# Edge loop rescheduled: segment sums one slot later on the tensor engine, products and columns ahead of accumulation on the vector engine, warm-up matmuls removed

A Trainium2 kernel in raw Bass, reviewed for correctness before it was run.

## The reference

~~~python
import numpy as np
import jax
import jax.numpy as jnp
def _softmax(x, axis=-1):
    return jax.nn.softmax(x, axis=axis)
def _gelu(x):
    return jax.nn.gelu(x, approximate=True)
def _silu(x):
    return jax.nn.silu(x)
def _sigmoid(x):
    return jax.nn.sigmoid(x)
def _layernorm(x, axis=-1, eps=1e-05):
    m = jnp.mean(x, axis=axis, keepdims=True)
    v = jnp.var(x, axis=axis, keepdims=True)
    return (x - m) / jnp.sqrt(v + eps)
def _scatter_add(tgt, idx, src, axis=0):
    return tgt.at[idx].add(src)
def _segment_sum(src, seg, n):
    return jax.ops.segment_sum(src, seg, n)
kernel_name = 'mk_gnn_preln_d1_gnn_r8_450712'
def setup_inputs(seed: int=0):
    np.random.seed(seed)
    _w = jnp.asarray
    def _rec_inputs():
        import jax
        import jax.numpy as jnp
        _gk = jax.random.key(seed)
        x = -0.000202 + 1 * jax.random.normal(jax.random.fold_in(_gk, 1), (12500, 128), jnp.float32)
        src = jax.random.randint(jax.random.fold_in(_gk, 2), (200000,), 0, 12500, jnp.int32)
        dst = jnp.minimum((12500 * jax.random.uniform(jax.random.fold_in(_gk, 3), (200000,)) ** 2.0).astype(jnp.int32), 99999)
        _o = jnp.argsort(dst, stable=True)
        src = src[_o]
        dst = dst[_o]
        edge_attr_4 = -0.0005303 + 1.00001 * jax.random.normal(jax.random.fold_in(_gk, 12), (200000, 4), jnp.float32)
        edge_weight = jax.random.uniform(jax.random.fold_in(_gk, 13), (200000,), jnp.float32, 0.0, 5.99999)
        node_vec1 = jax.random.uniform(jax.random.fold_in(_gk, 14), (12500, 1), jnp.float32, 0.0, 1)
        return (x, src, dst, edge_attr_4, edge_weight, node_vec1)
    x, src, dst, edge_attr_4, edge_weight, node_vec1 = _rec_inputs()
    def _L0_gnn_setup():
        import jax, jax.numpy as jnp
        import numpy as np
        N_NODES = 6250
        N_EDGES = 62500
        MUL = 32
        NUM_RBF = 8
        CUTOFF = 6.0
        def _forward(node_input, node_attr, edge_sh_attr, edge_scalar_distances, edge_src, edge_dst, sc_ws, sc_wv, lin1_ws, lin1_wv, fc_w1, fc_w2, fc_w3, lin2_ws, lin2_wv, alpha_w):
            N = node_input.shape[0]
            dt = node_input.dtype
            d = edge_scalar_distances[:, None]
            freqs = jnp.arange(1, NUM_RBF + 1, dtype=dt) * (jnp.pi / CUTOFF)
            fd = d * freqs
            small = jnp.abs(fd) < 1e-06
            safe_fd = jnp.where(small, jnp.ones_like(fd), fd)
            rbf = jnp.where(small, jnp.ones_like(fd), jnp.sin(safe_fd) / safe_fd)
            cut = (d <= CUTOFF).astype(dt) * (0.5 * (jnp.cos(jnp.pi * d / CUTOFF) + 1.0))
            rbf = cut * rbf
            h = jax.nn.silu(rbf @ fc_w1 / jnp.sqrt(jnp.asarray(NUM_RBF, dt)))
            h = jax.nn.silu(h @ fc_w2 / jnp.sqrt(jnp.asarray(64.0, dt)))
            weight = h @ fc_w3 / jnp.sqrt(jnp.asarray(64.0, dt))
            w00, w01, w10, w11 = jnp.split(weight, 4, axis=1)
            x_s = node_input[:, :MUL]
            x_v = node_input[:, MUL:].reshape(N, MUL, 3)
            a = node_attr
            def fctp(xs, xv, ws, wv, n_in):
                inv = 1.0 / jnp.sqrt(jnp.asarray(n_in, dt))
                s = xs @ ws * a * inv
                v = jnp.einsum('nim,io->nom', xv, wv) * a[:, :, None] * inv
                return (s, v)
            sc_s, sc_v = fctp(x_s, x_v, sc_ws, sc_wv, MUL)
            l1_s, l1_v = fctp(x_s, x_v, lin1_ws, lin1_wv, MUL)
            gs = l1_s[edge_src]
            gv = l1_v[edge_src]
            sh0 = edge_sh_attr[:, 0:1]
            sh1 = edge_sh_attr[:, 1:4]
            o00 = w00 * gs * sh0
            o01 = w01[:, :, None] * gs[:, :, None] * sh1[:, None, :]
            o10 = w10[:, :, None] * gv * sh0[:, :, None]
            o11 = w11 * (jnp.einsum('ecm,em->ec', gv, sh1) / jnp.sqrt(jnp.asarray(3.0, dt)))
            msg_s = jnp.concatenate([o00, o11], axis=1)
            msg_v = jnp.concatenate([o01, o10], axis=1)
            cnt = jax.ops.segment_sum(jnp.ones((edge_dst.shape[0],), dt), edge_dst, num_segments=N)
            cnt = jnp.clip(cnt, 1.0)[:, None]
            agg_s = jax.ops.segment_sum(msg_s, edge_dst, num_segments=N) / cnt
            agg_v = jax.ops.segment_sum(msg_v, edge_dst, num_segments=N) / cnt[:, :, None]
            inv2 = 1.0 / jnp.sqrt(jnp.asarray(2 * MUL, dt))
            l2_s = agg_s @ lin2_ws * a * inv2
            l2_v = jnp.einsum('nim,io->nom', agg_v, lin2_wv) * a[:, :, None] * inv2
            alpha = jnp.tanh(agg_s @ alpha_w * a * inv2)
            out_s = sc_s + alpha * l2_s
            out_v = sc_v + alpha[:, :, None] * l2_v
            return jnp.concatenate([out_s, out_v.reshape(N, 3 * MUL)], axis=1)
        key = jax.random.key(seed)
        ks = jax.random.split(key, 16)
        f = jnp.float32
        return {'node_input': jax.random.normal(ks[0], (N_NODES, 4 * MUL), dtype=f), 'node_attr': jnp.ones((N_NODES, 1), dtype=f), 'edge_sh_attr': jax.random.normal(ks[1], (N_EDGES, 4), dtype=f), 'edge_scalar_distances': jax.random.uniform(ks[2], (N_EDGES,), dtype=f, minval=0.1, maxval=CUTOFF), 'edge_src': jax.random.randint(ks[3], (N_EDGES,), 0, N_NODES, dtype=jnp.int32), 'edge_dst': jax.random.randint(ks[4], (N_EDGES,), 0, N_NODES, dtype=jnp.int32), 'sc_ws': jax.random.normal(ks[5], (MUL, MUL), dtype=f), 'sc_wv': jax.random.normal(ks[6], (MUL, MUL), dtype=f), 'lin1_ws': jax.random.normal(ks[7], (MUL, MUL), dtype=f), 'lin1_wv': jax.random.normal(ks[8], (MUL, MUL), dtype=f), 'fc_w1': jax.random.normal(ks[9], (NUM_RBF, 64), dtype=f), 'fc_w2': jax.random.normal(ks[10], (64, 64), dtype=f), 'fc_w3': jax.random.normal(ks[11], (64, 4 * MUL), dtype=f), 'lin2_ws': jax.random.normal(ks[12], (2 * MUL, MUL), dtype=f), 'lin2_wv': jax.random.normal(ks[13], (2 * MUL, MUL), dtype=f), 'alpha_w': jax.random.normal(ks[14], (2 * MUL, 1), dtype=f) * 0.1}
    _L0_gnn_all = _L0_gnn_setup()
    _L0_gnn_in = {k: v for k, v in _L0_gnn_all.items() if k in ('sc_ws', 'sc_wv', 'lin1_ws', 'lin1_wv', 'fc_w1', 'fc_w2', 'fc_w3', 'lin2_ws', 'lin2_wv', 'alpha_w')}
    del _L0_gnn_all
    return {'x': x, 'src': src, 'dst': dst, 'edge_attr_4': edge_attr_4, 'edge_weight': edge_weight, 'node_vec1': node_vec1, 'L0_gnn_sc_ws': _L0_gnn_in['sc_ws'], 'L0_gnn_sc_wv': _L0_gnn_in['sc_wv'], 'L0_gnn_lin1_ws': _L0_gnn_in['lin1_ws'], 'L0_gnn_lin1_wv': _L0_gnn_in['lin1_wv'], 'L0_gnn_fc_w1': _L0_gnn_in['fc_w1'], 'L0_gnn_fc_w2': _L0_gnn_in['fc_w2'], 'L0_gnn_fc_w3': _L0_gnn_in['fc_w3'], 'L0_gnn_lin2_ws': _L0_gnn_in['lin2_ws'], 'L0_gnn_lin2_wv': _L0_gnn_in['lin2_wv'], 'L0_gnn_alpha_w': _L0_gnn_in['alpha_w']}
def reference(x, src, dst, edge_attr_4, edge_weight, node_vec1, L0_gnn_sc_ws, L0_gnn_sc_wv, L0_gnn_lin1_ws, L0_gnn_lin1_wv, L0_gnn_fc_w1, L0_gnn_fc_w2, L0_gnn_fc_w3, L0_gnn_lin2_ws, L0_gnn_lin2_wv, L0_gnn_alpha_w):
    import jax
    import jax.numpy as jnp
    def _L0_gnn_ref(node_input, node_attr, edge_sh_attr, edge_scalar_distances, edge_src, edge_dst, sc_ws, sc_wv, lin1_ws, lin1_wv, fc_w1, fc_w2, fc_w3, lin2_ws, lin2_wv, alpha_w):
        import jax, jax.numpy as jnp
        import numpy as np
        N_NODES = 6250
        N_EDGES = 62500
        MUL = 32
        NUM_RBF = 8
        CUTOFF = 6.0
        def _forward(node_input, node_attr, edge_sh_attr, edge_scalar_distances, edge_src, edge_dst, sc_ws, sc_wv, lin1_ws, lin1_wv, fc_w1, fc_w2, fc_w3, lin2_ws, lin2_wv, alpha_w):
            N = node_input.shape[0]
            dt = node_input.dtype
            d = edge_scalar_distances[:, None]
            freqs = jnp.arange(1, NUM_RBF + 1, dtype=dt) * (jnp.pi / CUTOFF)
            fd = d * freqs
            small = jnp.abs(fd) < 1e-06
            safe_fd = jnp.where(small, jnp.ones_like(fd), fd)
            rbf = jnp.where(small, jnp.ones_like(fd), jnp.sin(safe_fd) / safe_fd)
            cut = (d <= CUTOFF).astype(dt) * (0.5 * (jnp.cos(jnp.pi * d / CUTOFF) + 1.0))
            rbf = cut * rbf
            h = jax.nn.silu(rbf @ fc_w1 / jnp.sqrt(jnp.asarray(NUM_RBF, dt)))
            h = jax.nn.silu(h @ fc_w2 / jnp.sqrt(jnp.asarray(64.0, dt)))
            weight = h @ fc_w3 / jnp.sqrt(jnp.asarray(64.0, dt))
            w00, w01, w10, w11 = jnp.split(weight, 4, axis=1)
            x_s = node_input[:, :MUL]
            x_v = node_input[:, MUL:].reshape(N, MUL, 3)
            a = node_attr
            def fctp(xs, xv, ws, wv, n_in):
                inv = 1.0 / jnp.sqrt(jnp.asarray(n_in, dt))
                s = xs @ ws * a * inv
                v = jnp.einsum('nim,io->nom', xv, wv) * a[:, :, None] * inv
                return (s, v)
            sc_s, sc_v = fctp(x_s, x_v, sc_ws, sc_wv, MUL)
            l1_s, l1_v = fctp(x_s, x_v, lin1_ws, lin1_wv, MUL)
            gs = l1_s[edge_src]
            gv = l1_v[edge_src]
            sh0 = edge_sh_attr[:, 0:1]
            sh1 = edge_sh_attr[:, 1:4]
            o00 = w00 * gs * sh0
            o01 = w01[:, :, None] * gs[:, :, None] * sh1[:, None, :]
            o10 = w10[:, :, None] * gv * sh0[:, :, None]
            o11 = w11 * (jnp.einsum('ecm,em->ec', gv, sh1) / jnp.sqrt(jnp.asarray(3.0, dt)))
            msg_s = jnp.concatenate([o00, o11], axis=1)
            msg_v = jnp.concatenate([o01, o10], axis=1)
            cnt = jax.ops.segment_sum(jnp.ones((edge_dst.shape[0],), dt), edge_dst, num_segments=N)
            cnt = jnp.clip(cnt, 1.0)[:, None]
            agg_s = jax.ops.segment_sum(msg_s, edge_dst, num_segments=N) / cnt
            agg_v = jax.ops.segment_sum(msg_v, edge_dst, num_segments=N) / cnt[:, :, None]
            inv2 = 1.0 / jnp.sqrt(jnp.asarray(2 * MUL, dt))
            l2_s = agg_s @ lin2_ws * a * inv2
            l2_v = jnp.einsum('nim,io->nom', agg_v, lin2_wv) * a[:, :, None] * inv2
            alpha = jnp.tanh(agg_s @ alpha_w * a * inv2)
            out_s = sc_s + alpha * l2_s
            out_v = sc_v + alpha[:, :, None] * l2_v
            return jnp.concatenate([out_s, out_v.reshape(N, 3 * MUL)], axis=1)
        return _forward(node_input, node_attr, edge_sh_attr, edge_scalar_distances, edge_src, edge_dst, sc_ws, sc_wv, lin1_ws, lin1_wv, fc_w1, fc_w2, fc_w3, lin2_ws, lin2_wv, alpha_w)
    h = jnp.maximum(_layernorm(x, axis=-1), 0.0)
    x = x + _L0_gnn_ref(h, node_vec1, edge_attr_4, edge_weight, src, dst, L0_gnn_sc_ws, L0_gnn_sc_wv, L0_gnn_lin1_ws, L0_gnn_lin1_wv, L0_gnn_fc_w1, L0_gnn_fc_w2, L0_gnn_fc_w3, L0_gnn_lin2_ws, L0_gnn_lin2_wv, L0_gnn_alpha_w)
    return x
_drawn_inputs = setup_inputs
def setup_inputs(seed=0):
    import zlib
    import numpy as np
    out = dict(_drawn_inputs(seed))
    spreads = {}
    factors = {}
    for name, (base, spread) in spreads.items():
        noise = np.random.default_rng([zlib.crc32(name.encode()), seed]).standard_normal(out[name].shape)
        drawn = base * np.exp(spread * noise) if base else spread * noise
        out[name] = jnp.asarray(drawn.astype(out[name].dtype))
    for name, factor in factors.items():
        out[name] = (out[name] * factor).astype(out[name].dtype)
    return out
~~~

## The kernel before

This version passed the check below.

Parts that the change does not touch are left out, as marked.

~~~python
from contextlib import ExitStack
from dataclasses import dataclass
import numpy as np
import concourse.bass as bass
from concourse import mybir
F32 = mybir.dt.float32
I32 = mybir.dt.int32
ALU = mybir.AluOpType
ACT = mybir.ActivationFunctionType
AX_X = mybir.AxisListType.X
P = 128
NODES, DIM = 12500, 128
EDGES = 200000
MUL, RBF, HID = 32, 8, 64
CUTOFF = 6.0
EPS = 1e-5
TILES = 6
GROUP = TILES * P
SLOTS = 4
QUAD = SLOTS * GROUP
ITERS = EDGES // QUAD
assert EDGES - ITERS * QUAD <= GROUP
SEGS = 16
SEG = QUAD // SEGS
UNIT = 2 * SEG
UNITS = QUAD // (2 * UNIT)
EDGES_PAD = (ITERS + 2) * QUAD
GROUPS = (ITERS + 1) * SLOTS
OFFSET = [u * GROUP for u in range(SLOTS)]
PAIRS = TILES // 2
META = 5 * TILES
HALVES = 2
NEAR = P // HALVES
HALF_GROUP = GROUP // HALVES
assert HALF_GROUP == UNIT == PAIRS * P
NO_NODE = 1 << 20
RING = 3
WARM = 2
NBLK = -(-NODES // P)
NB = 4
STEPS = NBLK // NB
REST = NBLK - STEPS * NB
REST_ROWS = [min(P, NODES - (STEPS * NB + j) * P) for j in range(REST)]
MSG = 8 * MUL
assert REST == 2 and NB == 4
assert STEPS % RING == 0 and (ITERS - 2 - STEPS) % RING == 0 and NB == 2 * REST
COUNT, COLS = MSG, MSG + 1
ALPHA, L2 = 0, 1 + DIM
EARLY = 22
EARLY0 = 42
PLAIN = EARLY0 - 3 - STEPS
TAIL = NBLK - EARLY * NB
PAIR = 2
assert EARLY0 % RING == 0 and PLAIN % RING == 0 and (EARLY - 1) % RING == 0
assert EARLY0 + EARLY == ITERS - 1 and TAIL == 2 * NB + REST
LAST_ROWS = 112
assert PAIRS * LAST_ROWS >= EDGES - ITERS * QUAD and EDGES - ITERS * QUAD <= HALF_GROUP
WINDOW_STEPS = (9, 14, 19)
WIDEST_STEP = 20
SPAN = 4 * CUTOFF
TINY = 2e-5 / SPAN
FAR = 65536.0 / SPAN
ROUND = 1.5 * 2 ** 23
TURN = float(np.nextafter(np.float32(2 * np.pi), np.float32(0)))
@dataclass(frozen=True)
class Turn:
    i: object
    phase: int
    full: object
    def ahead(self, k):
# ... lines 71 to 74 left out
def turn_in(t, first, k):
    start = turn_of(first)
    return Turn(RING * t + first, start.phase, t + start.full).ahead(k)
def at_least(eng, sem, value):
    if not isinstance(value, int) or value > 0:
        eng.wait_ge(sem, value)
def gnn_kernel(nc, x, src, dst, sh, dist, node_vec, sc_ws, sc_wv, lin1_ws, lin1_wv,
               fc_w1, fc_w2, fc_w3, lin2_ws, lin2_wv, alpha_w, out):
    lin_table = nc.dram_tensor("lin_table", [NODES, DIM], F32, kind="Internal").ap()
    near_table = nc.dram_tensor("near_table", [GROUPS * P], F32, kind="Internal").ap()
    skip_table = nc.dram_tensor("skip_table", [NODES, DIM], F32, kind="Internal").ap()
    key_table = nc.dram_tensor("key_table", [GROUPS * GROUP], F32, kind="Internal").ap()
# ... lines 87 to 93 left out
    GB = len(group_blocks())
# ... lines 95 to 106 left out
    with ExitStack() as top:
        def sb(name, shape, dt=F32, ctx=top):
            return ctx.enter_context(nc.sbuf_tensor(name, shape, dt))
# ... lines 110 to 112 left out
        w1 = sb("w1", [P, SEGS // 2, P])
        w2 = sb("w2", [P, P])
        w3 = sb("w3", [P, 2, P])
        w_sc = sb("w_sc", [P, DIM])
        w_lin2 = sb("w_lin2", [P, 2, L2])
# ... lines 118 to 136 left out
        OB = 3
        lin_out = sb("lin_out", [P, OB, NB, DIM])
        lin_stored = [top.enter_context(nc.semaphore(f"lin_stored{b}")) for b in range(OB)]
        with ExitStack() as st:
            def s1(name, shape, dt=F32):
                return sb(name, shape, dt, st)
            def sem(name):
                return st.enter_context(nc.semaphore(name))
            XB, HB = 6, 3
# ... lines 146 to 179 left out
            turns_all = s1("turns_all", [1, 1])
            short_of = s1("short_of", [1, GROUPS - EARLY0 * SLOTS])
            worst = s1("worst", [1, 1])
            missed = s1("missed", [1, 1])
            psT = st.enter_context(nc.psum_tensor("psT", [P, 2, NB * P], F32))
            psN = st.enter_context(nc.psum_tensor("psN", [P, 2, NB, DIM], F32))
            psW = st.enter_context(nc.psum_tensor("psW", [P, 512], F32))
            psA = st.enter_context(nc.psum_tensor("psA", [P, 512], F32))
# ... lines 188 to 205 left out
            AGG = (NBLK + 1) * COLS
            PIECES = STEPS - 3
            WEIGHT_STEPS = STEPS - 5
# ... lines 209 to 213 left out
            with nc.Block() as block:
                @block.sync
                def _(sp):
# ... lines 217 to 228 left out
                    def weights():
# ... lines 230 to 232 left out
                        for half in range(2):
                            rows = slice(half * HID, (half + 1) * HID)
                            yield w2[rows, rows], fc_w2
                            yield w3[rows, half, :], fc_w3
                        yield w_sc_m[0:MUL, 0:MUL], sc_ws
                        yield w_lin2_m[0:HID, 0, 1:1 + MUL], lin2_ws
# ... lines 239 to 382 left out
                def _(dve):
                    def stats(n):
                        if n > 0:
                            dve.wait_ge(x_in[n % XB], 16 * (len(range(n % XB or XB, n, XB)) + (1 if n < STEPS else REST)))
                        at_least(dve, mean_ready, n - XB + 1)
                        for k in range(blocks(n)):
# ... lines 389 to 517 left out
                    dve.tensor_scalar(w1[:], w1[:], per_harmonic[:, 0:1], float(-CUTOFF / (SPAN * np.pi)), ALU.mult, ALU.mult).then_inc(const_step, 1)
                    dve.tensor_scalar(w3[:], w3[:], float(HID ** -0.5), None, ALU.mult).then_inc(const_step, 1)
        passes = nc.values_load(passes_i[0:1, 0:1], min_val=1, max_val=-(-NODES // NEAR) * NBLK + 1)
        with ExitStack() as st:
# ... lines 522 to 524 left out
            def sem(name):
                sems.append(st.enter_context(nc.semaphore(name)))
# ... lines 527 to 567 left out
            ps_skip = st.enter_context(nc.psum_tensor("ps_skip", [P, NB * P], F32))
            ps_early = ps_skip[:, 0:PAIR * L2].rearrange("p (b c) -> p b c", c=L2)
            ps_h1 = st.enter_context(nc.psum_tensor("ps_h1", [P, 512], F32))
            ps_h2 = st.enter_context(nc.psum_tensor("ps_h2", [P, 512], F32))
            ps_w = st.enter_context(nc.psum_tensor("ps_w", [P, 8 * P], F32))
            ps_near = st.enter_context(nc.psum_tensor("ps_near", [P, 512], F32))
            ps_sums = st.enter_context(nc.psum_tensor("ps_sums", [P, 512], F32))
            ps_meta = st.enter_context(nc.psum_tensor("ps_meta", [P, 512], F32))
# ... lines 576 to 617 left out
            def landed(s, u):
                if isinstance(s.i, int) and s.i == ITERS:
                    return 16 * (TILES * ITERS + PAIRS)
                return 16 * (TILES * RING * s.full + TILES * (s.phase + 1))
# ... lines 622 to 642 left out
            REST_X = 16 * REST
            SKIP_STORES = 16 * (REST + STEPS)
            def skip_rows(i):
                return [(b, REST_ROWS[b]) for b in range(REST)] if isinstance(i, int) else [(b, P) for b in range(NB)]
            def skip_block(i, b):
                return STEPS * NB + b if isinstance(i, int) else i * NB + (b - NB)
            KEY_STEPS = HALVES
            NEAR_FIRST, NEAR_PER = GB + 3, 2
            NEAR_STEPS = [NEAR_FIRST + NEAR_PER * (b + 1) for b in range(GB)]
# ... lines 652 to 662 left out
            with nc.Fori(0, passes):
                nc.sync.sem_clear(range(sems[0].num, sems[0].num + len(sems)))
                nc.all_engine_barrier()
                with nc.Block() as block:
                    @block.sync
                    def _(sp):
# ... lines 669 to 686 left out
                        def store_skip(i):
                            sp.wait_ge(skip_ready, i + 1)
                            if isinstance(i, int):
                                for b, rows in skip_rows(0):
                                    sp.dma_start(rest_rows(skip_table, b), x_in[0:rows, b]).then_inc(rows_stored, 16)
                            else:
                                sp.dma_start(node_rows(skip_table, i - 1), x_in[:]).then_inc(rows_stored, 16)
                        def load_early(s):
                            n = s.i - EARLY0
                            sp.wait_ge(rows_stored, SKIP_STORES + (0 if isinstance(n, int) and n == 0 else 16 * (n - 1)))
                            sp.dma_start(early_rows[s.phase], node_rows(skip_table, n)).then_inc(early_in[s.phase], 16)
                        def store_early(s):
                            n = s.i - EARLY0
                            sp.wait_ge(early_ready, early_pairs(n, NB // PAIR))
                            sp.dma_start(node_rows(out, n), early_rows[s.phase]).then_inc(rows_stored, 16)
# ... lines 702 to 727 left out
                        def body(s, share=False, early=False, store=False):
                            if share and not isinstance(s.i, int):
                                sp.wait_ge(rows_stored, REST_X + 16 * (s.i - 1))
                                load_step(s.i - 1)
                            if early:
                                load_early(s)
                            at_least(sp, msg_ready, s.i * SLOTS)
                            load_src(s.ahead(2))
                            sp.wait_ge(quot_ready, s.i + 1)
# ... lines 737 to 748 left out
                        with sp.Fori(0, PLAIN // RING) as t:
                            for k in range(RING):
                                body(turn_in(t, 1 + STEPS, k))
                        for i in range(1 + STEPS + PLAIN, EARLY0):
                            body(turn_of(i))
                        body(turn_of(EARLY0), early=True)
                        with sp.Fori(0, (EARLY - 1) // RING) as t:
                            for k in range(RING):
                                body(turn_in(t, EARLY0 + 1, k), early=True, store=True)
                        store_early(turn_of(EARLY0 + EARLY - 1))
                        sp.wait_ge(gathered[0], landed(turn_of(ITERS), 0))
                        sp.wait_ge(gathered[SLOTS - 1], landed(turn_of(ITERS - 1), SLOTS - 1))
# ... lines 761 to 774 left out
                    def _(pool):
                        def gather(s, u, first=False):
                            if not first:
                                if u == 0:
                                    pool.wait_ge(src_in[s.phase], src_loads(s))
                                pool.wait_ge(near_ready, s.i * SLOTS + u - SLOTS + 1)
                                pool.nop(nofuse=True)
                            rows = slice(0, LAST_ROWS if isinstance(s.i, int) and s.i == ITERS else P)
                            tiles = range(TILES)[held(s.i)]
                            for k, t in enumerate(tiles):
# ... lines 785 to 801 left out
                        pool.dma_reset()
                    @block.tensor
                    def _(pe):
                        def layer1(i, k):
                            i, k = i + k // UNITS, k % UNITS
                            if k == 0:
                                pe.wait_ge(rbf_ready, i + 1)
                            at_least(pe, h1_ready, i * UNITS + k)
                            rows = slice(k * 4 * RBF, (k + 1) * 4 * RBF)
                            for part in range(2):
                                mm = pe.matmul(ps_h1[:, part * SEG:(part + 1) * SEG], w1[rows, 2 * k + part, :], rbf[rows, :],
                                               start=True, stop=True)
                            mm.then_inc(h1_done, 1)
                        def layer2(i, k, first=False):
                            i, k = i + k // UNITS, k % UNITS
                            if first:
                                pe.wait_ge(h1_ready, k + 1)
                            at_least(pe, h2_ready, i * UNITS + k)
                            pe.matmul(ps_h2[:, 0:UNIT], w2[:], h1[:, k % 2, :], start=True, stop=True).then_inc(h2_done, 1)
                        def layer3(i, u):
                            i, u = i + u // SLOTS, u % SLOTS
                            if isinstance(i, int) and (i == ITERS or (i == 0 and u == 0)):
                                pe.wait_ge(h2_ready, i * UNITS + u + 1)
                            at_least(pe, w_copied, i * SLOTS + u)
                            for _ in range(WARM):
                                pe.matmul(ps_w[:, TILES * P:], w2[:], w3[:], start=True, stop=True)
                            cols = h2[:, u % 2, :].rearrange("p (c j) -> p j c", j=PAIRS)
                            for j in range(PAIRS):
                                mm = pe.matmul(ps_w[:, 2 * j * P:(2 * j + 2) * P], cols[:, j, :], w3[:], start=True, stop=True)
                            mm.then_inc(w_ready, 1)
                        def near_layer(i, u):
                            n = i * SLOTS + u
                            pe.wait_ge(msg_ready, n + 1)
                            if isinstance(i, int) and i == ITERS:
                                pe.wait_ge(near_copied, n)
                            for j in range(PAIRS):
                                for half in range(1 if isinstance(i, int) and i == ITERS else HALVES):
                                    t = j * HALVES + half
                                    mm = pe.matmul(ps_near[half * NEAR:(half + 1) * NEAR, 0:MSG + 1], onehot[:, u, t, :], msg[:, u % 2, t, :],
                                                   start=(j == 0), stop=(j == PAIRS - 1))
                            mm.then_inc(near_ready, 1)
                        def segment_sum(i, u):
                            n = i * SLOTS + u
                            pe.wait_ge(near_copied, n + 1)
                            if not last_group(i):
                                pe.wait_ge(agg_ready, n + 1)
                            pe.matmul(ps_nodes(i), far_hot[:, u, :], near_sums[:, u % 2, :], start=True, stop=True).then_inc(sums_ready, 1)
                        def turn_early(n, k):
                            if isinstance(n, int) and n == 0 and k == 0:
                                pe.wait_ge(skip_ready, STEPS + 1)
                            else:
                                pe.wait_ge(early_kept, early_pairs(n, k))
                            for b in range(PAIR):
                                for c in range(2):
                                    mm = pe.transpose(ps_skip[:, (2 * b + c) * P:(2 * b + c + 1) * P], early_block(n, PAIR * k + b)[:, c * P:(c + 1) * P], ident[:])
                            mm.then_inc(early_turned, 1)
                        def apply_early(n, k):
                            pe.wait_ge(early_copied, early_pairs(n, k) + 1)
                            for b in range(PAIR):
                                for c in range(2):
                                    mm = pe.matmul(ps_early[:, b, :], sumT[:, (2 * b + c) * P:(2 * b + c + 1) * P], w_lin2[:, c, :], start=(c == 0), stop=(c == 1))
                            mm.then_inc(early_done, 1)
                        def turn_rows(i):
                            pe.wait_ge(centered, i + 1)
                            at_least(pe, skip_ready, i)
                            for b, rows in skip_rows(i):
                                mm = pe.transpose(ps_skip[:, b * P:b * P + rows], rows_in[0:rows, b, :], ident[0:rows, 0:rows])
                            mm.then_inc(rows_turned, 1)
                        def skip_layer(i):
                            pe.wait_ge(hT_ready, i + 1)
                            for b, rows in skip_rows(i):
                                mm = pe.matmul(ps_skip[0:rows, b * P:(b + 1) * P], hT_in[:, b * P:b * P + rows], w_sc[:], start=True, stop=True)
                            mm.then_inc(sc_done, 1)
                        layer1(0, 0)
                        layer1(0, 1)
                        layer2(0, 0, first=True)
                        layer1(0, 2)
                        layer2(0, 1, first=True)
                        layer3(0, 0)
                        def body(i, share=False, early=False, finish=False, last=False):
                            for u in range(SLOTS):
                                if share and u == 1:
                                    turn_rows(i)
                                if not last or u + 3 <= SLOTS:
                                    layer1(i, u + 3)
                                if not last or u + 2 <= SLOTS:
                                    layer2(i, u + 2)
                                layer3(i, u + 1)
                                if u > 0:
                                    segment_sum(i, u - 1)
                                elif not isinstance(i, int) or i > 0:
                                    segment_sum(i - 1, SLOTS - 1)
                                near_layer(i, u)
                                if share and u == 1:
                                    skip_layer(i)
                                if finish and u == 0:
                                    apply_early(i - 1 - EARLY0, 1)
                                if early and u == 1:
                                    turn_early(i - EARLY0, 0)
                                if early and u == 2:
                                    apply_early(i - EARLY0, 0)
                                if early and u == 3:
                                    turn_early(i - EARLY0, 1)
                        body(0, share=True)
                        with pe.Fori(1, STEPS + 1) as i:
                            body(i, share=True)
                        with pe.Fori(STEPS + 1, EARLY0) as i:
                            body(i)
                        for i in range(EARLY0, EARLY0 + EARLY):
                            body(i, early=True, finish=i > EARLY0)
                        body(ITERS - 1, finish=True, last=True)
                        segment_sum(ITERS - 1, SLOTS - 1)
                        near_layer(ITERS, 0)
                        segment_sum(ITERS, 0)
                    @block.scalar
                    def _(act):
                        def distances(s):
                            act.wait_ge(dist_landed[s.phase], loads(s))
                            at_least(act, quot_ready, s.i)
                            act.activation(far[:], dist_in[:, s.phase], ACT.Abs, scale=float(1 / SPAN)).then_inc(far_step, 1)
                        def sines(i):
                            act.wait_ge(frac_ready, i + 1)
                            act.activation(frac[:], frac[:], ACT.Sin, scale=TURN).then_inc(sine_ready, 1)
                            act.wait_ge(sine_ready, i + 1)
                            act.activation(frac[:, 1, :], frac[:, 1, :], ACT.Square).then_inc(square_ready, 1)
                        def silu1(i, k):
                            i, k = i + k // UNITS, k % UNITS
                            act.wait_ge(h1_done, i * UNITS + k + 1)
                            act.activation(h1[:, k % 2, :], ps_h1[:, 0:UNIT], ACT.Silu,
                                           scale=float(RBF ** -0.5)).then_inc(h1_ready, 1)
                        def silu2(i, k):
                            i, k = i + k // UNITS, k % UNITS
                            act.wait_ge(h2_done, i * UNITS + k + 1)
                            act.activation(h2[:, k % 2, :], ps_h2[:, 0:UNIT], ACT.Silu,
                                           scale=float(HID ** -0.5)).then_inc(h2_ready, 1)
                        def scale_lin(s, u):
# ... lines 938 to 940 left out
                            if u == 0:
                                act.wait_ge(harm_in[s.phase], loads(s))
                            at_least(act, w_read, n - 1)
                            for j in range(TILES)[held(s.i)]:
                                last = act.activation(lin_sh0[:, u % 2, j, :], slot_tiles(s, u)[:, j, :], ACT.Copy,
                                                      scale=harm[:, s.phase, u, harm_col(j):harm_col(j) + 1])
                            last.then_inc(lin_sh0_ready, 1)
                        def copy_w(i, u):
                            i, u = i + u // SLOTS, u % SLOTS
                            n = i * SLOTS + u
                            act.wait_ge(w_ready, n + 1)
                            at_least(act, w_read, n - 1)
                            act.activation(w_sb[:, u % 2, :], ps_w[:, 0:TILES * P], ACT.Copy).then_inc(w_copied, 1)
                        def copy_near(i, u):
                            n = i * SLOTS + u
                            act.wait_ge(near_ready, n + 1)
                            act.activation(near_sums[:, u % 2, :], ps_near[:, 0:MSG + 1], ACT.Copy).then_inc(near_copied, 1)
                        def center(i):
                            act.wait_ge(x_landed, REST_X + 16 * i)
# ... lines 960 to 975 left out
                        def keep_early(n, k):
                            act.wait_ge(early_done, early_pairs(n, k) + 1)
                            if not isinstance(n, int) or n > 0:
                                act.wait_ge(early_ready, early_pairs(n, k) - 1)
                            act.activation(early_l2[:, k], ps_early, ACT.Copy).then_inc(early_kept, 1)
# ... lines 981 to 997 left out
                        def body(s, share=False, early=False, finish=False, last=False):
                            i = s.i
                            n = i - EARLY0
                            for u in range(SLOTS):
                                if u == 0:
                                    sines(i + 1)
                                if u == 1 and not last:
                                    distances(s.ahead(2))
                                if share and u == 1:
# ... lines 1007 to 1015 left out
                                if early and u == 3:
                                    keep_early(n, 0)
                                if not last or u + 3 <= SLOTS:
                                    silu1(i, u + 3)
                                if not last or u + 2 <= SLOTS:
                                    silu2(i, u + 2)
                                copy_w(i, u + 1)
                                if share and u == 0:
                                    center(i)
                                if not last or u + 2 <= SLOTS:
                                    scale_lin(s, u + 2)
                                copy_near(i, u)
# ... lines 1028 to 1037 left out
                        with act.Fori(0, PLAIN // RING) as t:
                            for k in range(RING):
                                body(turn_in(t, 1 + STEPS, k))
                        for i in range(1 + STEPS + PLAIN, EARLY0):
                            body(turn_of(i))
                        body(turn_of(EARLY0), early=True)
                        with act.Fori(0, (EARLY - 1) // RING) as t:
                            for k in range(RING):
                                body(turn_in(t, EARLY0 + 1, k), early=True, finish=True)
                        body(turn_of(ITERS - 1), finish=True, last=True)
                    @block.vector
                    def _(dve):
# ... lines 1050 to 1091 left out
                        def quotient(s):
                            i = s.i
                            at_least(dve, rbf_ready, i)
                            dve.wait_ge(far_step, 2 * i + 2)
                            dve.wait_ge(frac_ready, i + 1)
                            dve.reciprocal(ps_quot, far[:]).then_inc(recip_done, 1)
                            dve.wait_ge(recip_done, i + 1)
                            dve.scalar_tensor_tensor(out=ps_quot, in0=dist_in[:, s.phase], scalar=CUTOFF, in1=ps_quot,
                                                     op0=ALU.is_le, op1=ALU.mult).then_inc(quot_ready, 1)
                        dve.memset(msg[:, :, :, MSG:], 1.0).then_inc(agg_ready, 1)
                        advance()
                        keys(0)
                        def fractions(i):
# ... lines 1105 to 1107 left out
                            dve.tensor_scalar(ps_k, far[:], per_turn[:, 0:1], ROUND, ALU.mult, ALU.add).then_inc(k_ready, 1)
                            at_least(dve, rbf_ready, i)
                            dve.tensor_scalar(ps_quot, far[:], ROUND / 2, -ROUND / 2, ALU.add, ALU.add).then_inc(half_ready, 1)
                            dve.wait_ge(k_ready, 2 * i + 1)
                            dve.tensor_scalar(ps_k, ps_k, -ROUND, None, ALU.add).then_inc(k_ready, 1)
                            dve.wait_ge(half_ready, i + 1)
                            at_least(dve, square_ready, i)
                            dve.tensor_tensor(frac[:, 1, :], far[:], ps_quot, ALU.subtract)
                            dve.wait_ge(k_ready, 2 * i + 2)
                            dve.scalar_tensor_tensor(out=frac[:, 0, :], in0=far[:], scalar=per_turn[:, 0:1], in1=ps_k,
                                                     op0=ALU.mult, op1=ALU.subtract).then_inc(frac_ready, 1)
                        def basis(i):
                            dve.wait_ge(square_ready, i + 1)
                            dve.wait_ge(quot_ready, i + 1)
                            dve.scalar_tensor_tensor(out=ps_quot, in0=frac[:, 1, :], scalar=-1.0, in1=ps_quot,
                                                     op0=ALU.add, op1=ALU.mult).then_inc(cut_ready, 1)
                            at_least(dve, h1_done, i * UNITS)
                            dve.wait_ge(cut_ready, i + 1)
                            dve.tensor_tensor(rbf[:], frac[:, 0, :], ps_quot, ALU.mult).then_inc(rbf_ready, 1)
                        def products(s, u):
                            s, u = s.ahead(u // SLOTS), u % SLOTS
                            i = s.i
# ... lines 1130 to 1139 left out
                            dve.tensor_tensor(lin_sh[:, h], lin_v(s, u)[:, h], sh_vec(u)[:, h], ALU.mult).then_inc(lin_sh_ready, 1)
                        def columns(s, u):
                            s, u = s.ahead(u // SLOTS), u % SLOTS
                            i = s.i
                            n = i * SLOTS + u
                            h = held(i)
                            far = dve.tensor_scalar(far_hot[:, u, :], iota1[:], near_at_node[:, s.phase, u:u + 1], None, ALU.is_equal)
                            if isinstance(i, int) and i == ITERS:
                                far.then_inc(far_set, 1)
                                dve.wait_ge(far_set, 1)
# ... lines 1150 to 1156 left out
                        def late(s, u):
# ... lines 1158 to 1166 left out
                            dve.wait_ge(lin_sh0_ready, n + 1)
                            at_least(dve, near_ready, n - 1)
                            dve.tensor_tensor(o10[:, h], scaled[:, h, MUL:].rearrange("p t (m c) -> p t m c", m=3), spread_m(w_part(u, 2))[:, h],
                                              ALU.mult)
# ... lines 1171 to 1190 left out
                        def finish_early(s, k):
                            n = s.i - EARLY0
                            cols = slice(PAIR * k, PAIR * (k + 1))
                            dve.wait_ge(early_alpha_ready, early_pairs(n, k) + 1)
                            dve.tensor_tensor(early_gain[:, cols], early_alpha[:, cols], early_scale[:, cols], ALU.mult).then_inc(early_gain_ready, 1)
                            if k == 0:
                                dve.wait_ge(early_in[s.phase], 16 * (s.full - EARLY0 // RING + 1))
                            dve.wait_ge(early_gain_ready, early_pairs(n, k) + 1)
                            for b in range(PAIR):
# ... lines 1200 to 1203 left out
                        def skip_sum(i):
                            dve.wait_ge(sc_scaled, i + 1)
                            for b, rows in skip_rows(i) if isinstance(i, int) else ():
                                last = dve.tensor_tensor(x_in[0:rows, b, :], ps_skip[0:rows, b * P:(b + 1) * P], x_in[0:rows, b, :], ALU.add)
                            if not isinstance(i, int):
                                last = dve.tensor_tensor(x_in[:].rearrange("p b d -> p (b d)"), ps_skip[:], x_in[:].rearrange("p b d -> p (b d)"), ALU.add)
                            last.then_inc(skip_ready, 1)
                        def accumulate(i, u):
                            n = i * SLOTS + u
                            g = i * SLOTS + OFFSET[u] // GROUP
                            blk = dve.value_load(blk_i[0:1, bass.ds(g, 1)], min_val=0, max_val=NBLK - 1)
                            dve.wait_ge(sums_ready, n + 1)
                            dve.wait_ge(agg_ready, n + 1)
                            for k, (part, added) in enumerate(((at_lo, lo_added), (at_hi, agg_ready))):
                                rows = agg[:, bass.ds(blk * COLS + k * COLS, COLS)]
                                dve.scalar_tensor_tensor(out=rows, in0=ps_nodes(i), scalar=part[:, bass.ds(g, 1)],
                                                         in1=rows, op0=ALU.mult, op1=ALU.add).then_inc(added, 1)
                        fractions(0)
                        quotient(turn_of(0))
                        basis(0)
                        for b in range(1, GB):
                            keys(b)
                        dve.wait_ge(blk_ready, 1)
                        products(turn_of(0), 0)
                        columns(turn_of(0), 0)
                        late(turn_of(0), 0)
                        fractions(1)
                        quotient(turn_of(1))
                        products(turn_of(0), 1)
                        columns(turn_of(0), 1)
                        def body(s, share=False, early=False, finish=False, last=False):
                            i = s.i
                            n = i - EARLY0
                            for u in range(SLOTS):
                                if u > 1:
                                    accumulate(i, u - 2)
                                elif not isinstance(i, int) or i > 0:
                                    accumulate(i - 1, SLOTS - 2 + u)
                                if not last or u < SLOTS - 1:
                                    products(s, u + 2)
                                    columns(s, u + 2)
                                late(s, u + 1)
                                if u == 2 and share:
                                    skip_sum(i)
                                if u == 2 and not last:
                                    fractions(i + 2)
                                if u == 0:
                                    basis(i + 1)
                                if u == 3 and not last:
                                    quotient(s.ahead(2))
                                if finish and u == 1:
                                    finish_early(s.ahead(-1), 0)
                                    early_alphas(n - 1, 1)
                                if finish and u == 3:
                                    finish_early(s.ahead(-1), 1)
                                if early and u == 3:
                                    early_scales(n)
                                    early_alphas(n, 0)
                        body(turn_of(0), share=True)
                        with dve.Fori(0, STEPS // RING) as t:
                            for k in range(RING):
                                body(turn_in(t, 1, k), share=True)
                        with dve.Fori(0, PLAIN // RING) as t:
                            for k in range(RING):
                                body(turn_in(t, 1 + STEPS, k))
                        for i in range(1 + STEPS + PLAIN, EARLY0):
                            body(turn_of(i))
                        body(turn_of(EARLY0), early=True)
                        with dve.Fori(0, (EARLY - 1) // RING) as t:
                            for k in range(RING):
                                body(turn_in(t, EARLY0 + 1, k), early=True, finish=True)
                        body(turn_of(ITERS - 1), finish=True, last=True)
                        accumulate(ITERS - 1, SLOTS - 2)
                        accumulate(ITERS - 1, SLOTS - 1)
                        accumulate(ITERS, 0)
        with ExitStack() as st:
            def s3(name, shape, dt=F32):
                return sb(name, shape, dt, st)
            def sem(name):
                return st.enter_context(nc.semaphore(name))
# ... lines 1284 to 1293 left out
            ps_pair = st.enter_context(nc.psum_tensor("ps_pair", [P, PAIRS_3, 512], F32))
# ... lines 1295 to 1374 left out
def kernel(x, src, dst, edge_attr_4, edge_weight, node_vec1, L0_gnn_sc_ws, L0_gnn_sc_wv, L0_gnn_lin1_ws, L0_gnn_lin1_wv,
# ... lines 1376 to 1390 left out
    for name, a in inputs.items():
        arrays[f"in_{name}"] = np.ascontiguousarray(a)
        args.append(nc.dram_tensor(f"in_{name}", arrays[f"in_{name}"].shape, mybir.dt.from_np(arrays[f"in_{name}"].dtype),
                                   kind="ExternalInput").ap())
    args.append(nc.dram_tensor("out_dram", (NODES, DIM), F32, kind="ExternalOutput").ap())
# ... lines 1396 to 1398 left out
~~~

## The change

The change gives the edge loop more slack between engines. The tensor engine runs `segment_sum` two slots behind `near_layer` instead of one, so `segment_sum` need not wait for a copy of near sums that has only just started. The vector engine issues `products` and `columns` for the coming slot before it waits for the sums it accumulates. Waits that the old order implied are written out in `near_layer` and `turn_early`, a second `segment_sum` is added to the drain, and the warm-up matmuls in `layer3` are dropped.

~~~diff
--- before.py
+++ after.py
@@ -34,9 +34,8 @@
 HALF_GROUP = GROUP // HALVES
 assert HALF_GROUP == UNIT == PAIRS * P
 NO_NODE = 1 << 20
 RING = 3
-WARM = 2
 NBLK = -(-NODES // P)
 NB = 4
 STEPS = NBLK // NB
 REST = NBLK - STEPS * NB
@@ -822,19 +821,16 @@
                             i, u = i + u // SLOTS, u % SLOTS
                             if isinstance(i, int) and (i == ITERS or (i == 0 and u == 0)):
                                 pe.wait_ge(h2_ready, i * UNITS + u + 1)
                             at_least(pe, w_copied, i * SLOTS + u)
-                            for _ in range(WARM):
-                                pe.matmul(ps_w[:, TILES * P:], w2[:], w3[:], start=True, stop=True)
                             cols = h2[:, u % 2, :].rearrange("p (c j) -> p j c", j=PAIRS)
                             for j in range(PAIRS):
                                 mm = pe.matmul(ps_w[:, 2 * j * P:(2 * j + 2) * P], cols[:, j, :], w3[:], start=True, stop=True)
                             mm.then_inc(w_ready, 1)
                         def near_layer(i, u):
                             n = i * SLOTS + u
                             pe.wait_ge(msg_ready, n + 1)
-                            if isinstance(i, int) and i == ITERS:
-                                pe.wait_ge(near_copied, n)
+                            at_least(pe, near_copied, n)
                             for j in range(PAIRS):
                                 for half in range(1 if isinstance(i, int) and i == ITERS else HALVES):
                                     t = j * HALVES + half
                                     mm = pe.matmul(ps_near[half * NEAR:(half + 1) * NEAR, 0:MSG + 1], onehot[:, u, t, :], msg[:, u % 2, t, :],
@@ -846,8 +842,10 @@
                             if not last_group(i):
                                 pe.wait_ge(agg_ready, n + 1)
                             pe.matmul(ps_nodes(i), far_hot[:, u, :], near_sums[:, u % 2, :], start=True, stop=True).then_inc(sums_ready, 1)
                         def turn_early(n, k):
+                            if k == 0:
+                                pe.wait_ge(agg_ready, (EARLY0 + n) * SLOTS + 1)
                             if isinstance(n, int) and n == 0 and k == 0:
                                 pe.wait_ge(skip_ready, STEPS + 1)
                             else:
                                 pe.wait_ge(early_kept, early_pairs(n, k))
@@ -883,15 +881,15 @@
                                 if share and u == 1:
                                     turn_rows(i)
                                 if not last or u + 3 <= SLOTS:
                                     layer1(i, u + 3)
+                                if u > 1:
+                                    segment_sum(i, u - 2)
+                                elif not isinstance(i, int) or i > 0:
+                                    segment_sum(i - 1, SLOTS - 2 + u)
                                 if not last or u + 2 <= SLOTS:
                                     layer2(i, u + 2)
                                 layer3(i, u + 1)
-                                if u > 0:
-                                    segment_sum(i, u - 1)
-                                elif not isinstance(i, int) or i > 0:
-                                    segment_sum(i - 1, SLOTS - 1)
                                 near_layer(i, u)
                                 if share and u == 1:
                                     skip_layer(i)
                                 if finish and u == 0:
@@ -909,8 +907,9 @@
                             body(i)
                         for i in range(EARLY0, EARLY0 + EARLY):
                             body(i, early=True, finish=i > EARLY0)
                         body(ITERS - 1, finish=True, last=True)
+                        segment_sum(ITERS - 1, SLOTS - 2)
                         segment_sum(ITERS - 1, SLOTS - 1)
                         near_layer(ITERS, 0)
                         segment_sum(ITERS, 0)
                     @block.scalar
@@ -1234,15 +1233,15 @@
                         def body(s, share=False, early=False, finish=False, last=False):
                             i = s.i
                             n = i - EARLY0
                             for u in range(SLOTS):
+                                if not last or u < SLOTS - 1:
+                                    products(s, u + 2)
+                                    columns(s, u + 2)
                                 if u > 1:
                                     accumulate(i, u - 2)
                                 elif not isinstance(i, int) or i > 0:
                                     accumulate(i - 1, SLOTS - 2 + u)
-                                if not last or u < SLOTS - 1:
-                                    products(s, u + 2)
-                                    columns(s, u + 2)
                                 late(s, u + 1)
                                 if u == 2 and share:
                                     skip_sum(i)
                                 if u == 2 and not last:
~~~

## The check

The check is the build for the chip, then a run in the instruction-level simulator with its race detector on. The run must end, and the outputs must be finite and agree with the reference within bounds. The ways it can end:

A. it passes
B. a data race: two accesses to the same memory (SBUF, PSUM or DRAM) that nothing orders, a PSUM bank conflict among them
C. a semaphore race: a wait that different increments can meet, or an increment or clear that is not ordered with a wait and can change what the wait sees
D. deadlock or hang: instructions wait on each other for ever, whether the build finds the cycle, the simulator stops, or the run times out
E. NaN or inf turns up in an output or on the way
F. wrong values: finite, but they differ from the reference by more than the check allows
G. a read of memory that was never written or still holds another tile's data, or an access out of bounds
H. the build refuses the kernel: no space, an operand or instruction that the hardware rules do not allow, or a check of the builder such as low-precision accumulation
I. the chip stops the program with an error

## The review, before the run

Below, slot n = i * SLOTS + u. At step n the tensor engine now runs layer1(n+3), segment_sum(n-2), layer2(n+2), layer3(n+1), near_layer(n). The vector engine runs products(n+2), columns(n+2), accumulate(n-2), late(n+1).

**Checked and found safe**

- `ps_near`: near_layer(n) overwrites what copy_near(n-1) reads. The new `at_least(pe, near_copied, n)` orders them, which the old segment_sum(n-1) did before.
- `near_sums`, two slots: copy_near(n) overwrites the slot read by segment_sum(n-2). It waits for `near_ready` n+1, and segment_sum(n-2) precedes near_layer(n) on the tensor engine.
- `ps_sums`: segment_sum(n) waits for `agg_ready` n+1. The memset gives 1 and each accumulate gives 1, so accumulate(n-1) is done.
- `agg` in `turn_early`: at u = 1 the old segment_sum(i, 0) implied `agg_ready` 4i+1. The new `pe.wait_ge(agg_ready, (EARLY0 + n) * SLOTS + 1)` asks for the same value.
- Counts: steps u = 0 and 1 take slots 2 and 3 of i-1, and u = 2 and 3 take slots 0 and 1 of i. The drain adds ITERS-1 slots 2 and 3, then ITERS slot 0. Each slot is summed once.
- Deadlock: segment_sum(n-2) needs accumulate(n-3), from vector step n-1. That needs segment_sum(n-3), from tensor step n-1. In `turn_early`, accumulate(i-1, 3) needs a sum issued earlier in the same tensor step. No cycle appears.
- Warm-up removal: `copy_w` reads `ps_w[:, 0:TILES * P]`, and the three remaining matmuls write all of it.
- `onehot`, four slots: columns(n+2) reuses the slot of near_layer(n-2). The preceding late(n) executes `at_least(dve, near_ready, n - 1)`, which covers it.

**Doubtful place: `far_hot`**

`columns` begins with `far = dve.tensor_scalar(far_hot[:, u, :], ...)`, after u has been reduced modulo SLOTS. Columns(n+2) therefore writes slot (n+2) % 4, which is the slot of n-2. The reader is `pe.matmul(ps_nodes(i), far_hot[:, u, :], near_sums[:, u % 2, :], ...)` in segment_sum(n-2).

In the old order accumulate(n-2) came first, and its `dve.wait_ge(sums_ready, n + 1)` proved that this matmul had finished. That wait now comes after the write. The most recent accumulate before columns(n+2) is accumulate(n-3), which proves only segment_sum(n-3).

The other visible waits do not replace it:

- late(n) waits for near_layer(n-2), and also uses weights made by layer3(n). Those lie in tensor steps n-2 and n-1, while segment_sum(n-2) has moved to tensor step n.
- The gather for n+2 waits for `near_ready` n-1, which is again near_layer(n-2).
- `basis` at u = 0 waits for a layer1 that is issued before the segment sum of that step.
- No wait stands between the top of `columns` and the `far_hot` write.

The first case in numbers is i = 0, u = 2. Columns(4) writes `far_hot[:, 0]` and only then does accumulate(0) wait for `sums_ready` 1. Segment_sum(0) reads `far_hot[:, 0]` at tensor step 2, behind layer1(5). The vector engine has so far waited for `near_ready` 1, which precedes that matmul. The pattern repeats on every later step that calls `columns`, including columns(ITERS, 0) against segment_sum(ITERS-1, 0).

The Trainium skill's architecture page says engines run in parallel and synchronize only through semaphores. In practice late(n) is long, so the matmul may usually win and the values may even be right, but nothing enforces it. One escape would be a wait in the part of `products` not shown. It would have to imply segment_sum(n-2), and the old order gave no reason to write one.

This slot reuse deserves the least trust.

Chances: A 0.14, B 0.77, C 0.02, D 0.02, E 0.005, F 0.025, G 0.01, H 0.01, I 0.00.

Forecast: B

## The result

The version failed with a data race.

~~~text
RaceCondition: Single-core race (core 0)
WRITE(far_hot) without proper synchronization with prior op READ(far_hot) which is PE instruction #245, but this WRITE is only synchronized with PE instructions through #234.
Prior Instruction I-2352 :  PE Matmult wait:S[agg_ready]>=1 out=[dt.float32@ps_sums_set:[[512, 128], [1, 257]]] in=[dt.float32@near_sums_set:[[514, 128], [1, 257]], dt.float32@far_hot_set:[[512, 128], [1, 128]]] start_tensor_calc=True stop_tensor_calc=True tile_size=(128, 128) tile_position=(0, 0)  update:S[sums_ready]++1
Current Instruction I-6733 : DVE TensorScalarPtr out=[dt.float32@far_hot_set:[[512, 128], [1, 128]]] in=[dt.float32@iota1_set:[[128, 128], [1, 128]], dt.float32@near_at_node_set+4:[[12, 128], [1, 1]]] op0=AluOpType.is_equal reverse0=False op1=AluOpType.bypass reverse1=False apply_transpose=False is_tensor_scalar_addr=False is_scalar_tensor_tensor=False is_tensor_tensor_scan=False negate_second_output=False  update:S[far_ready]++1
~~~

## The repair

A later version passed the same check. Against the failing version:

~~~diff
--- before.py
+++ after.py
@@ -1230,23 +1230,24 @@
                         quotient(turn_of(1))
                         products(turn_of(0), 1)
                         columns(turn_of(0), 1)
                         def body(s, share=False, early=False, finish=False, last=False):
                             i = s.i
                             n = i - EARLY0
                             for u in range(SLOTS):
                                 if not last or u < SLOTS - 1:
                                     products(s, u + 2)
-                                    columns(s, u + 2)
                                 if u > 1:
                                     accumulate(i, u - 2)
                                 elif not isinstance(i, int) or i > 0:
                                     accumulate(i - 1, SLOTS - 2 + u)
+                                if not last or u < SLOTS - 1:
+                                    columns(s, u + 2)
                                 late(s, u + 1)
                                 if u == 2 and share:
                                     skip_sum(i)
                                 if u == 2 and not last:
                                     fractions(i + 2)
                                 if u == 0:
                                     basis(i + 1)
                                 if u == 3 and not last:
                                     quotient(s.ahead(2))
~~~

## Which parts matter

Each of these was run through the same check:

- only the part of the repair at lines 1239 to 1239 (from `columns(s, u + 2)`) of the failing version: deadlocked ("DeadlockException: Deadlock detected! / simulate(): machine quiescent with 16 timeline(s) still parked — deadlock: /   core 0 I-1421: parked on SemWait { wait: SyncWait { sync_type: semaphore, id: 231, ant_name: Some("skip_ready"), wait_mode: sem_ge_imm, wait_value: Some(1), wait_reg: None }, receive_overhead_ns: 0 }")
- only the part of the repair at lines 1244 to 1244 (from `late(s, u + 1)`) of the failing version: failed with a data race ("RaceCondition: Single-core race (core 0) / WRITE(far_hot) without proper synchronization with prior op WRITE(far_hot) which is DVE instruction #360, but this WRITE is only synchronized with DVE instructions through #359. / Prior Instruction I-6685 : DVE TensorScalarPtr out=[dt.float32@far_hot_set+256:[[512, 128], [1, 128]]] in=[dt.float32@iota1_set:[[128, 128], [1, 128]], dt.float32@near_at_node_set+2:[[12, 128], [1, 1]]] op0=AluOpType.is_equal reverse0=False op1=AluOpType.bypass reverse1=False apply_transpose=False is_tensor_scalar_addr=False is_scalar_")

## Why

**The fault.** `columns` begins by overwriting one of four `far_hot` slots:

`far = dve.tensor_scalar(far_hot[:, u, :], iota1[:], near_at_node[:, s.phase, u:u + 1], None, ALU.is_equal)`

Let n = i * SLOTS + u. At vector step n the call is columns(n+2), which writes slot (n+2) % 4. That slot last belonged to n-2, whose reader is the matmul in `segment_sum`:

`pe.matmul(ps_nodes(i), far_hot[:, u, :], near_sums[:, u % 2, :], ...)`

That matmul raises `sums_ready`. Among the waits shown, the first that tells the vector engine of it is in accumulate(n-2), through `dve.wait_ge(sums_ready, n + 1)` (there n is the slot being accumulated). The older body called accumulate(n-2) before columns(n+2). The change swapped them, so the write comes before the wait that used to release its slot.

**The message, counted out.**
- The prior matmul waits for `agg_ready` >= 1. `segment_sum` waits for n + 1, so this is n = 0, and its `far_hot` operand has no offset, which is slot 0.
- The write reads `near_at_node_set+4` in a row of 12, that is 3 phases of 4 slots: phase 1, slot 0. Its first use is columns(4), called at i = 0, u = 2.
- At that step the new body runs products(4), columns(4), and only then accumulate(0).

The other number fits too, if only matmuls and transposes are numbered. Going back from segment_sum(0) at #245, layer1(5) is #243 and #244. `skip_layer` is #241 and #242, and near_layer(1) is #235 to #240. The last matmul of layer3(2) is then #234. The vector engine knows of that one if late(2) waits for the copied weights, but that wait is in lines left out.

**The repair.** It moves `columns(s, u + 2)` below the accumulate branch and leaves `products(s, u + 2)` early. Accumulate(n-2) then waits for the increment of the very matmul that reads the slot, before columns(n+2) writes. This is a semaphore order and cures the fault. At i = 0 with u = 0 or 1 there is no accumulate, but slots 2 and 3 have no earlier `segment_sum` reader in that pass, and each pass begins behind `nc.all_engine_barrier()`.

**The parts.** Both halves of the move are needed.
- Deleting line 1239 alone leaves no `columns` call in the body, and the run deadlocks. In code order, `skip_sum(0)`, which raises `skip_ready`, stands after late(3) in vector step u = 2. `store_skip(0)` on the sync engine is one visible waiter for `skip_ready` >= 1. The waiter printed waits for an increment that the vector engine never reaches. Which wait stops the vector engine is not printed.
- Adding the later call alone runs `columns` twice per step. Offset 256 and `near_at_node_set+2` are columns(2), and the second write of `far_hot` slot 2 is not ordered after the first. That run stops at this earlier race and says nothing about the original one.

**What has nothing to do with it.** The repair keeps the later `segment_sum`, the new waits in `near_layer` and `turn_early`, the removal of `WARM` and the early `products`, and it passes. None of them is a fault in itself.

By the visible waits the vector reorder would also race against the old tensor order, since segment_sum(n-2) then followed layer3(n) directly. That is not run.

## On a chip

It could do harm: the Trainium skill's architecture page says the engines run in parallel and synchronize only through semaphores, and none orders this write after the matmul's read. If the write came first, segment_sum(n-2) would spread its sums by the one-hot matrix written for slot n+2, giving finite wrong values with no error. Nothing shown measures whether the timing would let that happen; the matmul may well finish first.

## The review in hindsight

The review named the cause, the buffer and the letter. The deciding step was to reduce the slot index and then look for the wait that frees the slot: "Columns(n+2) therefore writes slot (n+2) % 4, which is the slot of n-2", followed by "That wait now comes after the write."

It then tested the other visible waits it listed and found that none of them reaches segment_sum(n-2). Its case in numbers, columns(4) against segment_sum(0), is the pair in the tool's message.

One small gap is real. The `ps_sums` line says that "segment_sum(n) waits for `agg_ready` n+1" but drops the condition `if not last_group(i)`, so the final group was not closed by that argument. The worked case is right in citing `near_ready` 1, but the review had just given a closer bound, the weights from layer3(n), which is where the tool's #234 falls if matmuls and transposes alone are numbered. Neither affected the forecast.

## What to carry to other kernels

When two calls on one engine change places, list the waits inside the call that moves later, and check whether any write in the call that now goes first relied on them to free its slot. A wait written to read a result can also be the only proof that a matmul has finished with its operand. Reduce rotating indices to real slot numbers, here n+2 and n-2 modulo 4, and name the semaphore that covers each reuse.
